# A change to a kernel

A Trainium2 kernel in Tile. Each change is traced through the code before it is run; then its result is given, and at the end why.

## The inputs

From the reference program:

~~~python
kernel_name = 'mk_decoder_postln_d2_seqx_r4_4b9cbd'
~~~

The reference program's inputs, by name, type and shape:

~~~text
x: float32 [8, 256, 256]
ctx_768: float32 [8, 77, 192]
L0_attn_Wq: float32 [256, 256]
L0_attn_Wk: float32 [256, 256]
L0_attn_Wv: float32 [256, 512]
L0_attn_Wg: float32 [256, 512]
L0_attn_gk_w1: float32 [256, 16]
L0_attn_gk_w2: float32 [16, 256]
L0_attn_gk_b2: float32 [256]
L0_attn_g_norm_w: float32 [128]
L0_attn_Wo: float32 [512, 256]
L0_xattn_Wq: float32 [256, 256]
L0_xattn_bq: float32 [256]
L0_xattn_Wkv: float32 [512, 192]
L0_xattn_bkv: float32 [512]
L0_xattn_Wo: float32 [256, 256]
L0_xattn_bo: float32 [256]
L0_ffn_Wg: float32 [256, 8]
L0_ffn_W1: float32 [8, 256, 512]
L0_ffn_W2: float32 [8, 256, 512]
L0_ffn_W3: float32 [8, 512, 256]
L1_attn_Wq: float32 [256, 256]
L1_attn_bq: float32 [256]
L1_attn_Wk: float32 [256, 256]
L1_attn_bk: float32 [256]
L1_attn_Wv: float32 [256, 256]
L1_attn_bv: float32 [256]
L1_attn_Wo: float32 [256, 256]
L1_attn_bo: float32 [256]
L1_xattn_Wq: float32 [256, 256]
L1_xattn_bq: float32 [256]
L1_xattn_Wk: float32 [192, 256]
L1_xattn_bk: float32 [256]
L1_xattn_Wv: float32 [192, 256]
L1_xattn_bv: float32 [256]
L1_xattn_Wo: float32 [256, 256]
L1_xattn_bo: float32 [256]
L1_ffn_gate_w: float32 [8, 256]
L1_ffn_w1: float32 [8, 256, 256]
L1_ffn_b1: float32 [8, 256]
L1_ffn_w2: float32 [8, 256, 256]
L1_ffn_b2: float32 [8, 256]
~~~

## The kernel

This version passes the check below. Parts that the changes do not touch are left out, as marked.

~~~python
from contextlib import ExitStack
import numpy as np
import concourse.bass as bass
import concourse.tile as tile
from concourse import mybir
from concourse._compat import with_exitstack
from concourse.masks import make_identity
F32 = mybir.dt.float32
BF16 = mybir.dt.bfloat16
I32 = mybir.dt.int32
AF = mybir.ActivationFunctionType
ALU = mybir.AluOpType
AX = mybir.AxisListType
PSUM = bass.MemoryType.PSUM
P = 128
B, S, D = 8, 256, 256
NT = B * S
NC = NT // P
# ... lines 19 to 25 stand in the diff
CAP = int(1.25 * NT / NE)
NB0 = 2 * NT // P + NE - 1
NB1 = NE * CAP // P
EPS = 1e-5
BIG = 1e30
LEAST = 1.8048514e-35
WIDTHS = (1, 2, 4, 8, 16, 32, 64, 128)
NEAR = 6
@with_exitstack
def decoder_kernel(ctx: ExitStack, tc: tile.TileContext, a, out):
    nc = tc.nc
    cpool = ctx.enter_context(tc.tile_pool(name="const", bufs=1))
    small = ctx.enter_context(tc.tile_pool(name="small", bufs=4))
    ps = ctx.enter_context(tc.tile_pool(name="ps", bufs=8, space=PSUM))
    dram = ctx.enter_context(tc.tile_pool(name="dram", bufs=1, space=bass.MemoryType.DRAM))
    def mm(dst, pairs):
        n = len(pairs)
        for i, (l, r) in enumerate(pairs):
            nc.tensor.matmul(dst, l, r, start=(i == 0), stop=(i == n - 1))
    def load(pool, name, src, shape, pattern=None, eng=None, **kw):
# ... lines 46 to 48 left out
    def load_k(pool, name, src, n, eng=None):
        return load(pool, name, src, [P, src.shape[0] // P, n], "(c p) n -> p c n", p=P, eng=eng)
# ... lines 51 to 60 left out
    def load_col(pool, name, src, eng=None):
        return load(pool, name, src, [P, src.shape[0] // P], "(c p) -> p c", eng, p=P)
    ident = cpool.tile([P, P], F32, tag="ident", name="ident")
# ... lines 64 to 66 left out
    ones = cpool.tile([P, P], F32, tag="ones", name="ones")
    nc.gpsimd.memset(ones, 1.0)
    x = cpool.tile([P, NC, D], F32, tag="x", name="x")
    xT = cpool.tile([P, 2, NT], F32, tag="xT", name="xT")
# ... lines 71 to 76 left out
    def xt(dc, c):
        return xT[:, dc, c * P:(c + 1) * P]
    aw = ctx.enter_context(tc.tile_pool(name="attn_w", bufs=1, reuse_waits="tile"))
    def norm(b, y):
        st = small.tile([P, 2, 6], F32, tag="st2", name="st2")
# ... lines 82 to 97 left out
        pt = ps.tile([P, 2, 2, P], F32, tag="ps", name="pt_x")
# ... lines 99 to 116 left out
    def gla(late_loads):
        back = ExitStack()
        bw = back.enter_context(tc.tile_pool(name="gla_bw", bufs=1, side="right", reuse_waits="tile"))
        bk = back.enter_context(tc.tile_pool(name="gla_bk", bufs=2, side="right", reuse_waits="tile"))
        front = ExitStack()
        wp = front.enter_context(tc.tile_pool(name="gla_w", bufs=1, reuse_waits="tile"))
        gp = front.enter_context(tc.tile_pool(name="gla_g", bufs=2, reuse_waits="tile"))
        wk = front.enter_context(tc.tile_pool(name="gla_wk", bufs=2, reuse_waits="tile"))
# ... lines 125 to 129 left out
        wq = load_k(wp, "wq", a["L0_attn_Wq"], 256)
        wkk = load_k(wp, "wkk", a["L0_attn_Wk"], 256)
        load_batch(1)
        wv = load_k(wp, "wv", a["L0_attn_Wv"], 512)
        wg = load_k(wp, "wg", a["L0_attn_Wg"], 512)
# ... lines 135 to 140 left out
        def kept(pool, shape, tag, value, n=2):
            r = []
            for i in range(n):
                t = pool.tile(shape, F32, tag=f"{tag}{i}", name=f"{tag}{i}")
                (nc.gpsimd if len(made) % 2 else nc.vector).memset(t, value)
                made.append(t)
                r.append(t)
            return r
# ... lines 149 to 157 left out
        qT, kT, v, gate, bT, po_, on, y = {}, {}, {}, {}, {}, {}, {}, {}
        def turn_in(b):
            pt = ps.tile([P, 2, 2, P], F32, tag="ps", name="pt_in")
# ... lines 161 to 167 left out
                p = ps.tile([P, 2, S], F32, tag="ps", name="p_" + name)
# ... lines 169 to 180 left out
        def decays(b):
            rt = rts[b % 2]
            p = ps.tile([P, 2, S], F32, tag="ps", name="p_r")
            mm(p[0:16, 0, :], [(w1[:, dc, :], xT[:, dc, S * b:S * (b + 1)]) for dc in range(2)])
            nc.vector.tensor_copy(rt[0:16, :], p[0:16, 0, :])
            z = ps.tile([P, 2, S], F32, tag="ps", name="p_z")
# ... lines 187 to 196 left out
            be = gp.tile([P, 2, S], F32, tag="be", name="be")
            nc.gpsimd.memset(be, 1.0)
            tot = flat[2]
            for w in WIDTHS:
                n = 2 * S // (2 * w)
                pair = tot.rearrange("p (n h) -> p n h", h=2)
# ... lines 203 to 230 left out
            p = ps.tile([P, 512], F32, tag="ps", name="p_v")
# ... lines 232 to 236 left out
            p = ps.tile([P, 512], F32, tag="ps", name="p_g")
# ... lines 238 to 240 left out
            p = [ps.tile([P, 2, NEAR, 32], F32, tag="ps", name="p_near") for _ in range(2)]
# ... lines 242 to 263 left out
        def far(b, c):
            p = [ps.tile([P, 2, 2, P], F32, tag="ps", name="p_far") for _ in range(2)]
# ... lines 266 to 287 left out
        def outputs(b, c):
            aT = aTs[2 * (b % 2) + c]
            po = ps.tile([P, GH, DV], F32, tag="ps", name="p_o")
            for h in range(GH):
                hv = slice(h * DV, (h + 1) * DV)
                pairs = [(aT[:, h % 2, h // 2, :], v[b][:, c, hv])]
# ... lines 294 to 302 left out
            on[b, c] = bk.tile([P, GH, DV], F32, tag="on", name="on")
# ... lines 304 to 310 left out
            pt = ps.tile([P, GH, P], F32, tag="ps", name="pt_o")
# ... lines 312 to 316 left out
            py = ps.tile([P, 2, D], F32, tag="ps", name="p_y")
# ... lines 318 to 321 left out
        steps = [
# ... lines 323 to 330 left out
            (far, 0, 1),
# ... lines 332 to 340 left out
        for b in range(-2, B - 1):
            run(round_of(steps, b))
            if b == -1:
                nc.gpsimd.tensor_scalar(wo, wo, gw[:, 0:1], None, ALU.mult)
        last = round_of(steps, B - 1)
        n = 6 + 1
        run(last[:n - 1])
        front.close()
# ... lines 349 to 387 stand in the diff
            nc.scalar.copy(
                self.u[b][:, 2 * h:2 * h + 2, :].rearrange("p t q -> p (t q)"),
                pv.rearrange("p t q -> p (t q)"),
            )
        def divide(self, b):
            u = self.u.pop(b)
            o = self.o[b] = self.bk.tile([P, 2, H, DH], F32, tag="o", name="o")
            for c in range(2):
                pt = ps.tile([P, H, 32], F32, tag="ps", name="pt_u")
                for t in range(4):
                    nc.tensor.transpose(
                        pt[:, 4 * t:4 * t + 4, :].rearrange("p h d -> p (h d)"),
                        u[:, t, c * P:(c + 1) * P], ident,
                    )
                rc = small.tile([P, H], F32, tag="rc", name="rc")
                nc.vector.reciprocal(rc, pt[:, :, DH])
                nc.vector.tensor_tensor(
                    o[:, c], pt[:, :, 0:DH], rc.unsqueeze(2).broadcast_to([P, H, DH]), ALU.mult
                )
            xb = self.y[b] = self.bk.tile([P, 2, D], F32, tag="xb", name="xb")
            nc.gpsimd.tensor_tensor(
                xb, x[:, 2 * b:2 * b + 2, :], self.bo.unsqueeze(1).broadcast_to([P, 2, D]), ALU.add
            )
        def turn(self, b):
            o = self.o[b]
            pt = ps.tile([P, 2, 2, P], F32, tag="ps", name="pt_o")
            for c in range(2):
                for dc in range(2):
                    nc.tensor.transpose(
                        pt[:, c, dc, :], o[:, c, 8 * dc:8 * dc + 8, :].rearrange("p h d -> p (h d)"), ident
                    )
            oT = self.o[b] = self.bk.tile([P, 2, 2, P], F32, tag="oT", name="oT")
            nc.scalar.copy(oT.rearrange("p c k t -> p (c k t)"), pt.rearrange("p c k t -> p (c k t)"))
        def project(self, b):
            oT, xb = self.o.pop(b), self.y.pop(b)
            py = ps.tile([P, 2, D], F32, tag="ps", name="p_y")
            for c in range(2):
                mm(py[:, c, :], [(oT[:, c, dc, :], self.wo[:, dc, :]) for dc in range(2)])
            norm_batch(b, py, xb, self.bk)
    def xattn(w, ctxT, clamp, es):
# ... lines 428 to 496 stand in the diff
                    e[0:KV].rearrange("p i q -> p (i q)"), p[0:KV].rearrange("p i q -> p (i q)"), AF.Exp
# ... lines 498 to 512 stand in the diff
            (st.less_max, 0),
            (st.queries, 1, 1),
            (weigh, 0, 0),
            (st.turn, -1),
            (context, 2, 0),
            (context, 2, 1),
# ... lines 519 to 531 stand in the diff
    def self_attn(w, masks, es, fs):
        wkk, bk, wv, bv = w[2:6]
        kvp = fs.enter_context(tc.tile_pool(name="s_kv", bufs=1, side="right", reuse_waits="tile"))
        wk = fs.enter_context(tc.tile_pool(name="s_wk", bufs=2, side="right", reuse_waits="tile"))
        tk = es.enter_context(tc.tile_pool(name="s_tk", bufs=2, reuse_waits="tile"))
        st = Steps(w, max_buffers(kvp), wk, tk)
        vals = []
        for i in range(2):
            v = kvp.tile([P, 2, H, 32], F32, tag=f"vals{i}", name=f"vals{i}")
            nc.gpsimd.memset(v[:, :, :, DH:32], 1.0)
            vals.append(v)
# ... lines 543 to 556 stand in the diff
                mm(p[:, c, :], [(xt(dc, 2 * b + c), wv[:, dc, :]) for dc in range(2)])
                nc.vector.tensor_tensor(
                    vals[b % 2][:, c, :, 0:DH],
# ... lines 560 to 596 stand in the diff
                for j in range(4):
                    mm(pv[32 * j:32 * j + 32, i, :], [
                        (vals[b % 2][:, c, 8 * h + 4 * i + j, :], weights[b, h, j, c][:, i, :])
                        for c in range(2)
                    ])
            st.keep(b, h, pv)
        return [
            (st.less_max, 0),
            (st.queries, 1, 1),
            (weigh, 0, 0, 0),
            (keys, 1, 0),
            (weigh, 0, 0, 1),
            (st.turn, -1),
            (keys, 1, 1),
            (weigh, 0, 1, 0),
            (st.project, -1),
            (weigh, 0, 1, 1),
            (values, 1),
            (maxima, 1, 0, 0),
            (average, 0, 0),
            (maxima, 1, 0, 1),
            (average, 0, 1),
            (maxima, 1, 1, 0),
            (turn_batch, -1),
            (maxima, 1, 1, 1),
            (st.divide, 0),
            (st.queries, 2, 0),
        ]
    class Route:
        def __init__(self, layer, wg, pool, work):
            self.layer, self.wg, self.pool, self.work = layer, wg, pool, work
# ... lines 628 to 635 stand in the diff
            if layer:
                self.table = self.kept([NB1], "table")
                nc.vector.memset(self.table, 0.0)
                self.oh, self.ob = {}, {}
            else:
                self.oh = self.kept([2, NC, P], "oh", BF16)
        def kept(self, shape, tag, dtype=F32):
# ... lines 643 to 735 stand in the diff
            )
            nc.vector.tensor_tensor(self.table, self.table, p[:, 0:NB1], ALU.add)
    def turns(cs):
        return iota[:, 1:1 + 2 * NC].rearrange("p (c k) -> p k c", k=2)[:, :, cs]
    def gather(out, table, index):
        nc.gpsimd.indirect_dma_start(
# ... lines 742 to 744 left out
    def combine(b, ys, idx, wgt, wk):
        y = wk.tile([P, 2, D], F32, tag="yc", name="yc")
        for c in range(2):
            n = 2 * b + c
            for k in range(2):
                yg = wk.tile([P, D], F32, tag=f"yg{k}", name=f"yg{k}")
                gather(yg, ys, idx[:, k, n:n + 1])
                nc.vector.scalar_tensor_tensor(
                    y[:, c, :], yg, wgt[:, k, n:n + 1], y[:, c, :] if k else x[:, n, :], ALU.mult, ALU.add
                )
        norm(b, y)
    def ffn0(r, w1, w2, w3, ys, meanwhile):
        rows = r.rows.rearrange("c k p d -> (c k p) d")
        with ExitStack() as es:
# ... lines 759 to 765 stand in the diff
                over, iota[:, 0:NC].unsqueeze(1).broadcast_to([P, NE, NC]), float(P),
                p[:, 0:NE].unsqueeze(2).broadcast_to([P, NE, NC]), ALU.mult, ALU.is_lt,
            )
            nc.vector.tensor_reduce(nb, over, AX.X, ALU.add)
            before = gp.tile([P, NE, NE], F32, tag="before", name="before")
            base = gp.tile([P, NE], F32, tag="base", name="base")
            nc.vector.tensor_tensor(before, tri, nb.unsqueeze(1).broadcast_to([P, NE, NE]), ALU.mult)
            nc.vector.tensor_reduce(base, before, AX.X, ALU.add)
            t = gp.tile([P, 2, NC, NE], F32, tag="t", name="t")
            q = gp.tile([P, 2, NC], F32, tag="q", name="q")
            for k in range(2):
                nc.vector.tensor_tensor(
                    t[:, k], r.m[:, k], base.unsqueeze(1).broadcast_to([P, NC, NE]), ALU.mult
                )
            nc.vector.tensor_reduce(q, t, AX.X, ALU.add)
            nc.vector.tensor_tensor(r.blk, r.blk, q, ALU.add)
            pt = ps.tile([P, 512], F32, tag="ps", name="p_tok")
            for k in range(2):
                ob = gp.tile([P, NC, NB0], BF16, tag=f"ob{k}", name="ob")
                o2 = gp.tile([P, NC, 2, NB0], BF16, tag=f"o2{k}", name="o2")
# ... lines 786 to 805 left out
            be = gp.tile([P, NB0], F32, tag="be", name="be")
            bi = gp.tile([P, NB0], I32, tag="bei", name="bei")
# ... lines 808 to 830 left out
                pt = ps.tile([P, 512], F32, tag="ps", name="pt_g")
# ... lines 832 to 838 left out
                u = ps.tile([P, FF], F32, tag="ps", name="p_u")
                v = ps.tile([P, FF], F32, tag="ps", name="p_v")
# ... lines 841 to 852 left out
                pt = ps.tile([P, 512], F32, tag="ps", name="pt_h")
# ... lines 854 to 860 left out
                y = ps.tile([P, D], F32, tag="ps", name="p_y")
# ... lines 862 to 876 left out
    def ffn1(r, b1, b2, w1, w2, ys, dump):
        rows = r.rows.rearrange("c k p d -> (c k p) d")
        with ExitStack() as es:
            gp = es.enter_context(tc.tile_pool(name="m_g", bufs=1, reuse_waits="tile"))
            wk = es.enter_context(tc.tile_pool(name="m_wk", bufs=3, reuse_waits="tile"))
            src = gp.tile([P, NB1], I32, tag="src", name="src")
            dst = gp.tile([P, NB1], I32, tag="dst", name="dst")
            none = gp.tile([P, NB1], F32, tag="none", name="none")
            nc.vector.tensor_scalar(src, r.table, -float(P), 0.0, ALU.add, ALU.max)
            nc.vector.scalar_tensor_tensor(none, r.table, 0.0, dump, ALU.is_equal, ALU.mult)
            nc.vector.scalar_tensor_tensor(dst, r.table, -float(P), none, ALU.add, ALU.add)
# ... lines 888 to 894 stand in the diff
                t = gp.tile([P, 2, NC, NE], F32, tag="t", name="t")
                for k in range(2):
                    nc.vector.tensor_tensor(t[:, k], r.m[:, k], r.lg, ALU.mult)
                nc.vector.tensor_reduce(wgt, t, AX.X, ALU.add)
            raw, xgs, hTs, sent = {}, {}, {}, []
            def fetch(i):
                raw[i] = wk.tile([P, D], F32, tag="xg", name="xg", bufs=10)
                gather(raw[i], rows, src[:, i:i + 1])
            def turn_rows(i):
                g = raw.pop(i)
                if i % 5 == 0:
                    xgs[i // 5] = wk.tile([P, 2, 5 * P], F32, tag="xgT", name="xgT", bufs=2)
                pt = ps.tile([P, 512], F32, tag="ps", name="pt_g")
                for dc in range(2):
                    nc.tensor.transpose(pt[:, dc * P:(dc + 1) * P], g[:, dc * P:(dc + 1) * P], ident)
# ... lines 910 to 917 left out
                    u = ps.tile([P, CAP], F32, tag="ps", name="p_u")
# ... lines 919 to 921 left out
                y = ps.tile([P, D], F32, tag="ps", name="p_y")
# ... lines 923 to 974 left out
            def add_pair(g):
# ... lines 976 to 978 left out
                for c in range(4):
# ... lines 980 to 983 left out
                    st = small.tile([P, 6], F32, tag="st1", name="st1")
# ... lines 985 to 989 left out
            def norm_pair(g):
                (_, y), (mv, rs) = yc[g], stats[g]
                nm = wk.tile([P, 4], F32, tag="nm4", name="nm4")
                nc.vector.scalar_tensor_tensor(nm, mv[:, :, 0], -1.0, rs, ALU.mult, ALU.mult)
                for c in range(4):
                    nc.scalar.activation(
                        x[:, 4 * g + c, :], y[:, c, :], AF.Identity, bias=nm[:, c:c + 1], scale=rs[:, c:c + 1]
# ... lines 997 to 1000 left out
                    )
            for g in range(NG + 2):
                for f, n in ((fetch_pair, g), (add_pair, g - 1), (norm_pair, g - 2)):
                    if 0 <= n < NG:
                        f(n)
    def attn_weights(pool, n, wide):
# ... lines 1007 to 1014 stand in the diff
    def quarter(w):
        nc.vector.tensor_scalar(w[1], w[1], 0.25, None, ALU.mult)
    def load_experts(t, n, name, chunks):
        for e in range(NE):
            nc.sync.dma_start(
                out=t[:, e * chunks * n:(e + 1) * chunks * n].rearrange("p (k n) -> p k n", k=chunks),
                in_=a[name][e].rearrange("(k p) n -> p k n", p=P),
            )
    ys = dram.tile([2 * NT + NE * CAP, D], F32, tag="ys", name="ys")
    right, early = ExitStack(), ExitStack()
    with tc.tile_pool(name="x0_w", bufs=1) as xw:
        lent = {}
        def late_loads():
            lent["ctxT"] = load_192(aw, "ctxT", a["ctx_768"], B * KV)
            w_x0 = attn_weights(xw, "L0_xattn", True)
            lent["tri"] = load(aw, "tri", a["c_tri"], [P, NE, NE], "p (e f) -> p e f", e=NE)
# ... lines 1031 to 1045 stand in the diff
            back.close()
            rp = right.enter_context(tc.tile_pool(name="r0", bufs=1, side="right", reuse_waits="tile"))
            rw = right.enter_context(tc.tile_pool(name="r0_wk", bufs=1, side="right", reuse_waits="tile"))
            r0 = Route(0, wg0, rp, rw)
            f1 = early.enter_context(tc.tile_pool(name="ffn0_w1", bufs=1, side="right", reuse_waits="tile"))
            fw1 = f1.tile([P, NE * 2 * FF], F32, tag="fw1", name="fw1")
            load_experts(fw1, FF, "L0_ffn_W1", 2)
            steps.insert(len(steps) - 2, (r0.choose, -1))
            steps.insert(3, (r0.place, -2))
            for b in range(B + 2):
                run(round_of(steps, b))
    late = ctx.enter_context(tc.tile_pool(name="late_w", bufs=1, reuse_waits="tile"))
    with tc.tile_pool(name="ffn0_w", bufs=1, side="right", reuse_waits="tile") as fw:
        fw2 = fw.tile([P, NE * 2 * FF], F32, tag="fw2", name="fw2")
        fw3 = fw.tile([P, NE * 4 * D], F32, tag="fw3", name="fw3")
        load_experts(fw2, FF, "L0_ffn_W2", 2)
# ... lines 1062 to 1072 stand in the diff
    w_x1 = attn_weights(late, "L1_xattn", True)
    with ExitStack() as es:
        ck = es.enter_context(tc.tile_pool(name="c_wk", bufs=2, reuse_waits="tile"))
        fs = ExitStack()
        steps = self_attn(w_s1, masks, es, fs)
        steps.insert(4, (lambda b: combine(b, ys[0:NB0 * P, :], idx, wgt, ck), 3))
        steps.insert(len(steps) - 1, (turn_batch, 2))
        for b in range(-3, B):
# ... lines 1081 to 1084 left out
        rest = round_of(steps, B)
        xs = ExitStack()
        steps = xattn(w_x1, ctxT, 10000.0, xs)
        run(alternate(rest, round_of(steps, -2) + round_of(steps, -1)))
        rp = right.enter_context(tc.tile_pool(name="r1", bufs=1, side="right", reuse_waits="tile"))
        rw = right.enter_context(tc.tile_pool(name="r1_wk", bufs=2, side="right", reuse_waits="tile"))
# ... lines 1091 to 1097 left out
    fw = right.enter_context(tc.tile_pool(name="ffn1_w", bufs=1, side="right", reuse_waits="tile"))
# ... lines 1099 to 1106 left out
    ffn1(r1, b1, b2, m1, m2, ys, dump)
    right.close()
def _constants():
    u = np.arange(P)[:, None]
    t = np.arange(P)[None, :]
    s, r = np.arange(P)[:, None] % 32, np.arange(32)[None, :]
    near = [s == r]
    for w in WIDTHS[:NEAR - 1]:
        near.append((s // (2 * w) == r // (2 * w)) & (s % (2 * w) < w) & (r % (2 * w) >= w))
    far = np.stack([np.where(f, np.float32(-BIG), np.float32(0)) for f in (t > u, t < u)], 1)
    tri = (np.arange(NE)[None, :] < np.arange(NE)[:, None]).astype(np.float32)
    return {
        "c_near": np.stack(near, 1).astype(np.float32).reshape(P, NEAR * 32),
        "c_far": far.astype(np.float32).reshape(P, 2 * P),
        "c_upper": (u < t).astype(np.float32),
        "c_iota": np.ascontiguousarray(np.broadcast_to(np.arange(P, dtype=np.float32), (P, P))),
        "c_tid": (np.arange(P)[:, None] + P * np.arange(NC)[None, :]).astype(np.float32),
# ... lines 1124 to 1129 stand in the diff
def _laid_out(inputs):
    a = {k: np.asarray(v) for k, v in inputs.items()}
    a["x"] = a["x"].reshape(NT, D)
    a["ctx_768"] = a["ctx_768"].reshape(B * KV, DC).T
    wkv = a.pop("L0_xattn_Wkv").reshape(H, 2, DH, DC)
    bkv = a.pop("L0_xattn_bkv").reshape(H, 2, DH)
    for i, n in enumerate("kv"):
        a["L0_xattn_W" + n] = wkv[:, i].reshape(D, DC).T
# ... lines 1138 to 1149 stand in the diff
def kernel(**inputs):
    import concourse.bacc as bacc
    from concourse.bass_utils import run_bass_kernel_spmd
    nc = bacc.Bacc("TRN2", target_bir_lowering=False, num_devices=1)
    arrays, args = {}, {}
    for name, v in _laid_out(inputs).items():
        arrays[f"in_{name}"] = v
        args[name] = nc.dram_tensor(f"in_{name}", v.shape, mybir.dt.from_np(v.dtype), kind="ExternalInput").ap()
    out = nc.dram_tensor("out_0", (NT, D), F32, kind="ExternalOutput").ap()
# ... lines 1159 to 1161 left out
    return r.results[0]["out_0"].reshape(B, S, D)
~~~

## The check

Each version is built for the chip and then run in the instruction-level simulator with its race detector on. The run must end, and the outputs must be finite and agree with the reference within bounds. A version can fail by a data race, a semaphore race, a deadlock, NaN or inf, wrong values, a read of memory that it has not written, or a refusal by the build. The simulator fills memory that was never written with NaN and refuses most reads of bytes that still belong to an earlier tile. Tile gives a tile its slot at its first write; tiles of one tag take their slots in the order in which the code first writes them, while other ready work may be reordered; a deadlock over slots is found when the kernel is built. The race detector takes semaphore waits and drains, with what follows from them, as order. Queue order serves between TensorE's matmuls and transposes, except in the row-tile case below; on another engine it does not order a compute instruction's write after an earlier compute instruction's read, whatever the distance. It also counts as data races, when nothing orders them, two engines on one PSUM bank and 32-partition quadrant, reads included; two matmuls from different row tiles of one tiling mode into one bank and quadrant; and two Pool instructions in which different Q7 cores both read or both write the same 16 partitions, the cores being counted from each operand's start partition. A wait on an engine's compute instruction covers its earlier compute instructions. Most reads of SBUF or PSUM bytes last written under another tensor's name are refused, padding included.

## Change 1, to the kernel above

~~~diff
--- before.py
+++ after.py
@@ -19,7 +19,6 @@
 NG = NT // 512
 KV, DC = 77, 192
 H, DH = 16, 16
-HP = 32 * H
 GH, DV = 4, 128
 NE = 8
 FF = 512
@@ -349,39 +348,47 @@
         return last[n - 1:] + round_of(steps, B), back, w_x0
     def max_buffers(pool):
         r = []
-        for i in range(4):
-            m = pool.tile([P, 4, 4, 32], F32, tag=f"mx{i}", name=f"mx{i}")
+        for i in range(2):
+            m = pool.tile([P, 2, 4, 32], BF16, tag=f"mx{i}", name=f"mx{i}")
             nc.gpsimd.memset(m, 0.0)
             r.append(m)
         return r
     class Steps:
-        def __init__(self, w, mxs, wk, bk):
+        def __init__(self, w, mxs, wk, bk, clamp=None):
             self.wq, self.bq, _, _, _, _, self.wo, self.bo = w
-            self.mxs, self.wk, self.bk = mxs, wk, bk
-            self.qT, self.u, self.o, self.y = {}, {}, {}, {}
-        def mx(self, b, c):
-            return self.mxs[2 * (b % 2) + c]
-        def queries(self, b, h):
-            if h == 0:
-                self.qT[b] = self.wk.tile([P, 4, S], F32, tag="qT", name="qT", bufs=3)
-            p = ps.tile([P, 2, S], F32, tag="ps", name="p_q")
-            for i in range(2):
-                t = 2 * h + i
-                mm(p[:, i, :], [
-                    (self.wq[:, dc, t * P:(t + 1) * P], xT[:, dc, S * b:S * (b + 1)]) for dc in range(2)
-                ])
-                nc.scalar.activation(
-                    self.qT[b][:, t, :], p[:, i, :], AF.Identity, bias=self.bq[:, t:t + 1], scale=0.25
-                )
+            self.mxs, self.wk, self.bk, self.clamp = mxs, wk, bk, clamp
+            self.qT, self.m, self.mT, self.u, self.o, self.y = {}, {}, {}, {}, {}, {}
+        def less(self, b):
+            if b not in self.m:
+                self.m[b] = self.wk.tile([P, 2, 4, 4], F32, tag="m", name="m")
+            return self.m[b]
+        def queries(self, b, t):
+            if t == 0:
+                self.qT[b] = self.wk.tile([P, 2, S], F32, tag="qT", name="qT", bufs=3)
+            p = ps.tile([P, S], F32, tag="ps", name="p_q")
+            mm(p, [(self.wq[:, dc, t * P:(t + 1) * P], xT[:, dc, S * b:S * (b + 1)]) for dc in range(2)])
+            nc.scalar.activation(self.qT[b][:, t, :], p, AF.Identity, bias=self.bq[:, t:t + 1], scale=0.25)
         def less_max(self, b):
+            m, mx = self.m.pop(b), self.mxs[b % 2]
+            if self.clamp is not None:
+                nc.vector.tensor_scalar(m, m, -self.clamp, self.clamp - 80.0, ALU.max, ALU.min)
+            nc.vector.tensor_copy(mx[:, :, :, 0:4], m)
+            nc.vector.tensor_tensor(m, m, mx[:, :, :, 0:4], ALU.subtract)
+            nc.vector.tensor_copy(mx[:, :, :, 4:8], m)
+            nc.vector.tensor_tensor(mx[:, :, :, 8:12], m, mx[:, :, :, 4:8], ALU.subtract)
+            p = ps.tile([P, 2, P], BF16, tag="ps", name="p_mx")
             for c in range(2):
-                q = self.qT[b][:, :, c * P:(c + 1) * P]
-                p = ps.tile([P, 4, P], F32, tag="ps", name="p_mx")
-                for t in range(4):
-                    nc.tensor.transpose(
-                        p[:, t, :], self.mx(b, c)[:, t, :, :].rearrange("p j d -> p (j d)"), ident
-                    )
-                nc.vector.tensor_tensor(q, q, p, ALU.add)
+                nc.tensor.transpose(p[:, c, :], mx[:, c].rearrange("p j d -> p (j d)"), identb)
+            self.mT[b] = self.wk.tile([P, S], BF16, tag="mT", name="mT")
+            nc.scalar.copy(self.mT[b], p.rearrange("p c q -> p (c q)"))
+        def shift(self, b, tiles, t, n, start):
+            for a_ in range(2):
+                for j in range(4):
+                    r = slice(32 * j, 32 * j + 32)
+                    nc.tensor.matmul(
+                        tiles[j][0:n, a_, :], chosen[r, 2 * t + a_, 0:n], self.mT[b][r, :],
+                        start=(start and a_ == 0), stop=False, skip_group_check=True,
+                    )
         def keep(self, b, h, pv):
             if h == 0:
                 self.u[b] = self.bk.tile([P, 4, S], F32, tag="u", name="u")
@@ -428,69 +435,60 @@
         wkk, bk, wv, bv = w[2:6]
         kvp = es.enter_context(tc.tile_pool(name="x_kv", bufs=1, reuse_waits="tile"))
         wk = es.enter_context(tc.tile_pool(name="x_wk", bufs=2, reuse_waits="tile"))
-        st = Steps(w, max_buffers(kvp), wk, wk)
-        keys, vals = [], []
-        for i in range(2):
-            k = kvp.tile([P, 2, 4, 4, KV], F32, tag=f"keys{i}", name=f"keys{i}")
-            v = kvp.tile([P, 2, H, 32], F32, tag=f"vals{i}", name=f"vals{i}")
-            nc.gpsimd.memset(k, 0.0)
-            nc.gpsimd.memset(v[:, :, :, DH:32], 1.0)
-            keys.append(k)
-            vals.append(v)
-        def key_part(pair, t):
-            k = keys[pair % 2]
-            s = slice(2 * pair * KV, 2 * (pair + 1) * KV)
-            p = ps.tile([P, 2, KV], F32, tag="ps", name="p_k")
-            mm(p, [
+        st = Steps(w, max_buffers(kvp), wk, wk, clamp)
+        keys = kvp.tile([P, 2, B, 2, KV], F32, tag="keys", name="keys")
+        vals = kvp.tile([P, B, H, 32], F32, tag="vals", name="vals")
+        nc.gpsimd.memset(vals[:, :, :, DH:32], 1.0)
+        def key_part(t, four):
+            p = ps.tile([P, 4, KV], F32, tag="ps", name="p_k")
+            s = slice(4 * four * KV, 4 * (four + 1) * KV)
+            mm(p.rearrange("p b m -> p (b m)"), [
                 (wkk[:, 0, t * P:(t + 1) * P], ctxT[:, 0, s]),
                 (wkk[0:64, 1, t * P:(t + 1) * P], ctxT[0:64, 1, s]),
             ])
-            for j in range(4):
-                r = slice(32 * j, 32 * j + 32)
-                if j % 2:
-                    nc.scalar.activation(k[r, :, t, j, :], p[r], AF.Identity, bias=bk[r, t:t + 1])
-                else:
-                    nc.vector.tensor_scalar(k[r, :, t, j, :], p[r], bk[r, t:t + 1], None, ALU.add)
-        def value_part(pair, i):
-            v = vals[pair % 2]
-            p = ps.tile([P, 512], F32, tag="ps", name="p_v")
-            s = slice((2 * pair + i) * KV, (2 * pair + i + 1) * KV)
-            mm(p[0:KV, 0:D], [
-                (ctxT[:, 0, s], wv[:, 0, :]),
-                (ctxT[0:64, 1, s], wv[0:64, 1, :]),
-            ])
+            bs = slice(4 * four, 4 * four + 4)
+            nc.scalar.activation(
+                keys[:, t, bs, 0, :], p, AF.Identity, bias=bk[:, t:t + 1], scale=half[:, 0:1]
+            )
+            nc.vector.tensor_scalar(
+                keys[:, t, bs, 1, :], p, half[:, 1:2], bk[:, 2 + t:3 + t], ALU.mult, ALU.add
+            )
+        def value_part(b):
+            p = ps.tile([P, D], F32, tag="ps", name="p_v")
+            s = slice(b * KV, (b + 1) * KV)
+            mm(p[0:KV, :], [(ctxT[:, 0, s], wv[:, 0, :]), (ctxT[0:64, 1, s], wv[0:64, 1, :])])
             nc.vector.tensor_tensor(
-                v[0:KV, i, :, 0:DH],
-                p[0:KV, 0:D].rearrange("p (h d) -> p h d", h=H),
+                vals[0:KV, b, :, 0:DH],
+                p[0:KV, :].rearrange("p (h d) -> p h d", h=H),
                 bv[0:KV, :].rearrange("p (h d) -> p h d", h=H), ALU.add,
             )
         def context(b, part):
-            pair, i = divmod(b, 2)
-            if part < 2:
-                key_part(pair, 2 * i + part)
-            else:
-                value_part(pair, i)
-        def maxima(b, c, h):
-            k = keys[b // 2 % 2]
-            mx = st.mx(b, c)
-            for t in range(2 * h, 2 * h + 2):
-                p = ps.tile([P, 4, KV], F32, tag="ps", name="p_s")
-                mm(p.rearrange("p j m -> p (j m)"), [(
-                    st.qT[b][:, t, c * P:(c + 1) * P],
-                    k[:, b % 2, t, :, :].rearrange("p j m -> p (j m)"),
-                )])
-                nc.vector.tensor_reduce(mx[:, t, :, DH], p, AX.X, ALU.max, negate=True)
-            if clamp is not None and h:
-                m = mx[:, :, :, DH]
-                nc.vector.tensor_scalar(m, m, -clamp, clamp - 80.0, ALU.max, ALU.min)
+            if part == 2:
+                value_part(b)
+            elif b in (0, 2):
+                key_part(part, b // 2)
+        def maxima(b, c):
+            tiles = [ps.tile([P, 4, KV], F32, tag="ps", name="p_s") for _ in range(4)]
+            for t in range(2):
+                for j in range(4):
+                    r = slice(32 * j, 32 * j + 32)
+                    mm(tiles[j][:, 2 * t:2 * t + 2, :].rearrange("p a m -> p (a m)"), [(
+                        st.qT[b][r, t, c * P:(c + 1) * P],
+                        keys[r, t, b, :, :].rearrange("p a m -> p (a m)"),
+                    )])
+            for j, p in enumerate(tiles):
+                nc.vector.tensor_reduce(st.less(b)[:, c, j, :], p, AX.X, ALU.max, negate=True)
         weights = {}
-        def weigh(b, h):
-            k, qT = keys[b // 2 % 2], st.qT[b]
+        def weigh(b, t):
             tiles = [ps.tile([P, 2, S], F32, tag="ps", name="p_st") for _ in range(4)]
+            st.shift(b, tiles, t, KV, True)
             for i in range(2):
                 for j in range(4):
                     r = slice(32 * j, 32 * j + 32)
-                    mm(tiles[j][0:KV, i, :], [(k[r, b % 2, 2 * h + i, j, :], qT[r, 2 * h + i, :])])
+                    nc.tensor.matmul(
+                        tiles[j][0:KV, i, :], keys[r, t, b, i, :], st.qT[b][r, t, :],
+                        start=False, stop=(i == 1), skip_group_check=True,
+                    )
             for i, p in enumerate(tiles):
                 e = wk.tile([P, 2, S], F32, tag="e", name="e", bufs=8)
                 nc.scalar.activation(
@@ -498,15 +496,14 @@
                 )
                 if clamp is not None:
                     nc.vector.tensor_scalar(e[0:KV], e[0:KV], LEAST, 1.0, ALU.max, ALU.min)
-                weights[b, h, i] = e
+                weights[b, t, i] = e
         def average(b, h):
-            v = vals[b // 2 % 2]
             pv = ps.tile([P, 2, S], F32, tag="ps", name="p_pv")
             for i in range(2):
                 for j in range(4):
                     mm(
                         pv[32 * j:32 * j + 32, i, :],
-                        [(v[0:KV, b % 2, 8 * h + 4 * i + j, :], weights[b, h, j][0:KV, i, :])],
+                        [(vals[0:KV, b, 8 * h + 4 * i + j, :], weights[b, h, j][0:KV, i, :])],
                     )
             st.keep(b, h, pv)
         return [
@@ -519,13 +516,11 @@
             (weigh, 0, 1),
             (st.project, -1),
             (context, 2, 2),
-            (maxima, 1, 0, 0),
+            (maxima, 1, 0),
             (average, 0, 0),
-            (maxima, 1, 0, 1),
             (average, 0, 1),
-            (maxima, 1, 1, 0),
             (turn_batch, -1),
-            (maxima, 1, 1, 1),
+            (maxima, 1, 1),
             (st.divide, 0),
             (st.queries, 2, 0),
         ]
@@ -543,14 +538,14 @@
         kTs, weights = {}, {}
         def keys(b, h):
             if h == 0:
-                kTs[b] = wk.tile([P, 4, S], F32, tag="kT", name="kT")
-            p = ps.tile([P, 2, S], F32, tag="ps", name="p_k")
+                kTs[b] = wk.tile([P, 2, 2, S], F32, tag="kT", name="kT")
+            p = ps.tile([P, S], F32, tag="ps", name="p_k")
+            mm(p, [(wkk[:, dc, h * P:(h + 1) * P], xT[:, dc, S * b:S * (b + 1)]) for dc in range(2)])
             for i in range(2):
-                t = 2 * h + i
-                mm(p[:, i, :], [
-                    (wkk[:, dc, t * P:(t + 1) * P], xT[:, dc, S * b:S * (b + 1)]) for dc in range(2)
-                ])
-                nc.scalar.activation(kTs[b][:, t, :], p[:, i, :], AF.Identity, bias=bk[:, t:t + 1])
+                nc.scalar.activation(
+                    kTs[b][:, h, i, :], p, AF.Identity,
+                    bias=bk[:, 2 * i + h:2 * i + h + 1], scale=half[:, i:i + 1],
+                )
         def values(b):
             p = ps.tile([P, 2, D], F32, tag="ps", name="p_v")
             for c in range(2):
@@ -560,37 +555,44 @@
                     p[:, c, :].rearrange("p (h d) -> p h d", h=H),
                     bv.rearrange("p (h d) -> p h d", h=H), ALU.add,
                 )
-        def scores(a, m, h, c, name):
+        def masked(c, name):
             tiles = [ps.tile([P, 2, S], F32, tag="ps", name=name) for _ in range(4)]
             o = slice((1 - c) * P, (2 - c) * P)
             for j in range(4):
                 nc.tensor.matmul(
-                    tiles[j][:, :, o], masks[:, 2, :],
-                    masks[:, c, :].unsqueeze(1).broadcast_to([P, 2, P]),
+                    tiles[j][:, :, o], identb, masks[:, c, :].unsqueeze(1).broadcast_to([P, 2, P]),
                     start=True, stop=False, skip_group_check=True,
                 )
+            return tiles
+        def maxima(b, c, t):
+            tiles = masked(c, "p_s")
+            for j in range(4):
+                r = slice(32 * j, 32 * j + 32)
+                nc.tensor.matmul(
+                    tiles[j].rearrange("p a m -> p (a m)"), st.qT[b][r, t, c * P:(c + 1) * P],
+                    kTs[b][r, t, :, :].rearrange("p a m -> p (a m)"),
+                    start=False, stop=True, skip_group_check=True,
+                )
+            for j, p in enumerate(tiles):
+                nc.vector.tensor_reduce(
+                    st.less(b)[:, c, j, 2 * t:2 * t + 2], p, AX.X, ALU.max, negate=True
+                )
+        def weigh(b, t, c):
+            tiles = masked(c, "p_st")
+            st.shift(b, tiles, t, P, False)
             for i in range(2):
                 for j in range(4):
                     r = slice(32 * j, 32 * j + 32)
                     nc.tensor.matmul(
-                        tiles[j][:, i, :],
-                        a[r, 2 * h + i, c * P:(c + 1) * P], m[r, 2 * h + i, :],
+                        tiles[j][:, i, :], kTs[b][r, t, i, c * P:(c + 1) * P], st.qT[b][r, t, :],
                         start=False, stop=(i == 1), skip_group_check=True,
                     )
-            return tiles
-        def maxima(b, c, h):
-            mx = st.mx(b, c)
-            for i, p in enumerate(scores(st.qT[b], kTs[b], h, c, "p_s")):
-                nc.vector.tensor_reduce(
-                    mx[:, 2 * h:2 * h + 2, i, DH], p, AX.X, ALU.max, negate=True
-                )
-        def weigh(b, h, c):
-            for i, p in enumerate(scores(kTs[b], st.qT[b], h, c, "p_st")):
+            for i, p in enumerate(tiles):
                 e = wk.tile([P, 2, S], F32, tag="e", name="e", bufs=18)
                 nc.scalar.activation(
                     e.rearrange("p i q -> p (i q)"), p.rearrange("p i q -> p (i q)"), AF.Exp
                 )
-                weights[b, h, i, c] = e
+                weights[b, t, i, c] = e
         def average(b, h):
             pv = ps.tile([P, 2, S], F32, tag="ps", name="p_pv")
             for i in range(2):
@@ -628,8 +630,8 @@
             self.rows = dram.tile([NC, 2, P, D], F32, tag="rows", name="rows")
             self.lg = self.kept([NC, NE], "lg")
             self.m = self.kept([2, NC, NE], "m")
-            self.sel = self.kept([NC, NE], "sel")
-            self.acc = self.kept([NC + 1, NE], "acc")
+            self.sel = self.kept([NC, NE], "sel", BF16)
+            self.acc = self.kept([NC + 1, NE], "acc", BF16)
             nc.vector.memset(self.acc[:, 0, :], 0.0)
             self.row = self.kept([2, NC], "row")
             self.blk = self.kept([2, NC], "blk")
@@ -643,93 +645,110 @@
             return self.pool.tile([P, *shape], dtype, tag=tag, name=tag)
         def temp(self, shape, tag, dtype=F32, **kw):
             return self.work.tile([P, *shape], dtype, tag=tag, name=tag, **kw)
+        def chunks(self, b):
+            if b < B - 2:
+                return slice(2 * b - 2, 2 * b + 2) if b % 2 else None
+            return slice(2 * b, 2 * b + 2)
         def choose(self, b):
-            cs = slice(2 * b, 2 * b + 2)
             for k in range(2):
-                nc.sync.dma_start(out=self.rows[cs, k].rearrange("c p d -> p c d"), in_=x[:, cs, :])
+                nc.sync.dma_start(
+                    out=self.rows[2 * b:2 * b + 2, k].rearrange("c p d -> p c d"), in_=x[:, 2 * b:2 * b + 2, :]
+                )
+            cs = self.chunks(b)
+            if cs is None:
+                return
+            n = cs.stop - cs.start
             p = ps.tile([P, 512], F32, tag="ps", name="p_l")
-            for c in range(2):
-                mm(p[:, c * NE:(c + 1) * NE], [(xt(dc, 2 * b + c), self.wg[:, dc, :]) for dc in range(2)])
-            pl = p[:, 0:2 * NE].rearrange("p (c e) -> p c e", e=NE)
+            for c in range(n):
+                mm(p[:, c * NE:(c + 1) * NE], [(xt(dc, cs.start + c), self.wg[:, dc, :]) for dc in range(2)])
+            pl = p[:, 0:n * NE].rearrange("p (c e) -> p c e", e=NE)
             lg = self.lg[:, cs, :]
             if self.layer:
-                sm = self.temp([2], "sm")
+                sm = self.temp([4], "sm")[:, 0:n]
                 nc.vector.tensor_reduce(sm, pl, AX.X, ALU.max)
-                nc.vector.tensor_tensor(lg, pl, sm.unsqueeze(2).broadcast_to([P, 2, NE]), ALU.subtract)
+                nc.vector.tensor_tensor(lg, pl, sm.unsqueeze(2).broadcast_to([P, n, NE]), ALU.subtract)
                 nc.scalar.activation(lg, lg, AF.Exp)
                 nc.vector.tensor_reduce(sm, lg, AX.X, ALU.add)
                 nc.vector.reciprocal(sm, sm)
-                nc.vector.tensor_tensor(lg, lg, sm.unsqueeze(2).broadcast_to([P, 2, NE]), ALU.mult)
+                nc.vector.tensor_tensor(lg, lg, sm.unsqueeze(2).broadcast_to([P, n, NE]), ALU.mult)
             else:
                 nc.vector.tensor_copy(lg, pl)
-            mine = lg.unsqueeze(3).broadcast_to([P, 2, NE, NE])
-            other = lg.unsqueeze(2).broadcast_to([P, 2, NE, NE])
-            gt = self.temp([2, NE, NE], "gt")
-            eq = self.temp([2, NE, NE], "eq")
+            shape = [P, n, NE, NE]
+            mine = lg.unsqueeze(3).broadcast_to(shape)
+            other = lg.unsqueeze(2).broadcast_to(shape)
+            gt = self.temp([4, NE, NE], "gt")[:, 0:n]
+            eq = self.temp([4, NE, NE], "eq")[:, 0:n]
             nc.vector.tensor_tensor(gt, other, mine, ALU.is_gt)
             nc.vector.tensor_tensor(eq, other, mine, ALU.is_equal)
-            nc.vector.tensor_tensor(eq, eq, tri.unsqueeze(1).broadcast_to([P, 2, NE, NE]), ALU.mult)
+            nc.vector.tensor_tensor(eq, eq, tri.unsqueeze(1).broadcast_to(shape), ALU.mult)
             nc.vector.tensor_tensor(gt, gt, eq, ALU.add)
-            rk = self.temp([2, NE], "rk")
+            rk = self.temp([4, NE], "rk")[:, 0:n]
             nc.vector.tensor_reduce(rk, gt, AX.X, ALU.add)
             nc.vector.tensor_scalar(self.sel[:, cs, :], rk, 1.0, None, ALU.is_le)
-            for c in range(2 * b, 2 * b + 2):
+            for c in range(cs.start, cs.stop):
                 nc.vector.tensor_tensor(self.acc[:, c + 1, :], self.acc[:, c, :], self.sel[:, c, :], ALU.add)
             for k in range(2):
                 nc.vector.tensor_scalar(self.m[:, k, cs, :], rk, float(k), None, ALU.is_equal)
         def place(self, b):
-            cs = slice(2 * b, 2 * b + 2)
-            n = 2 * NE
+            cs = self.chunks(b)
+            if cs is None:
+                return
+            n = cs.stop - cs.start
             p = ps.tile([P, 512], F32, tag="ps", name="p_rank")
             pairs = [
                 (upper, self.sel[:, cs, :].rearrange("p c e -> p (c e)")),
-                (ones, self.acc[:, cs, :].rearrange("p c e -> p (c e)")),
+                (onesb, self.acc[:, cs, :].rearrange("p c e -> p (c e)")),
             ]
             if self.layer:
-                pairs.append((ones[0:1, :], caps[0:1, 0, :]))
-            mm(p[:, 0:n], pairs)
-            pos = p[:, 0:n].rearrange("p (c e) -> p c e", e=NE)
+                pairs.append((onesb[0:1, :], capb[0:1, 0:n * NE]))
+            mm(p[:, 0:n * NE], pairs)
+            pos = p[:, 0:n * NE].rearrange("p (c e) -> p c e", e=NE)
             if self.layer:
-                far = self.temp([2, NE], "far")
-                nc.vector.tensor_tensor(far, pos, caps[:, 1, :].rearrange("p (c e) -> p c e", e=NE), ALU.is_ge)
+                far = self.temp([4, NE], "far")[:, 0:n]
+                last = caps[:, 1, 0:NE].unsqueeze(1).broadcast_to([P, n, NE])
+                nc.vector.tensor_tensor(far, pos, last, ALU.is_ge)
                 nc.vector.scalar_tensor_tensor(far, far, 8192.0, pos, ALU.mult, ALU.add)
                 pos = far
-            t = self.temp([2, 2, NE], "t")
-            q = self.temp([2, 2], "q")
+            t = self.temp([2, n, NE], f"t{n}")
+            q = self.temp([2, n], f"q{n}")
             for k in range(2):
                 nc.vector.tensor_tensor(t[:, k], self.m[:, k, cs, :], pos, ALU.mult)
             nc.vector.tensor_reduce(q, t, AX.X, ALU.add)
             row, blk = self.row[:, :, cs], self.blk[:, :, cs]
-            bi = self.temp([2, 2], "bi", I32)
+            bi = self.temp([2, n], f"bi{n}", I32)
             nc.vector.tensor_scalar(blk, q, 1.0 / P, 1.0 / 256 - 0.5, ALU.mult, ALU.add)
             nc.vector.tensor_copy(bi, blk)
             nc.vector.tensor_copy(blk, bi)
             nc.vector.scalar_tensor_tensor(row, blk, -float(P), q, ALU.mult, ALU.add)
             if self.layer:
-                oh = self.oh[b] = self.temp([2, 2, P], "oh", BF16)
-                ob = self.temp([2, 2, NB1], "ob")
+                oh = self.oh[b] = self.temp([2, n, P], f"oh{n}", BF16)
+                shape = [P, 2, n, NB1]
+                ob = self.temp([2, n, NB1], f"ob{n}", BF16)
                 nc.vector.tensor_tensor(
-                    ob, iota[:, 0:NB1].unsqueeze(1).unsqueeze(1).broadcast_to([P, 2, 2, NB1]),
-                    blk.unsqueeze(3).broadcast_to([P, 2, 2, NB1]), ALU.is_equal,
-                )
-                o2 = self.ob[b] = self.temp([2, 2, 2, NB1], "o2", BF16)
+                    ob, iota[:, 0:NB1].unsqueeze(1).unsqueeze(1).broadcast_to(shape),
+                    blk.unsqueeze(3).broadcast_to(shape), ALU.is_equal,
+                )
+                o2 = self.ob[b] = self.temp([2, n, 2, NB1], f"o2{n}", BF16)
                 nc.vector.tensor_scalar(o2[:, :, :, 0, :], ob, tid[:, 0:1], None, ALU.mult)
                 nc.vector.tensor_tensor(
-                    o2[:, :, :, 1, :], ob, turns(cs).unsqueeze(3).broadcast_to([P, 2, 2, NB1]), ALU.mult
+                    o2[:, :, :, 1, :], ob, turns(cs).unsqueeze(3).broadcast_to(shape), ALU.mult
                 )
             else:
                 oh = self.oh[:, :, cs, :]
             for k in range(2):
-                for c in range(2):
+                for c in range(n):
                     nc.vector.tensor_scalar(
-                        oh[:, k, c, :], iota, self.row[:, k, 2 * b + c:2 * b + c + 1], None, ALU.is_equal
+                        oh[:, k, c, :], iotab, self.row[:, k, cs.start + c:cs.start + c + 1], None, ALU.is_equal
                     )
         def enter(self, b):
+            cs = self.chunks(b)
+            if cs is None:
+                return
             oh, ob = self.oh.pop(b), self.ob.pop(b)
             p = ps.tile([P, 512], F32, tag="ps", name="p_tok")
             mm(p[:, 0:2 * NB1], [
                 (oh[:, k, c, :], ob[:, k, c].rearrange("p i n -> p (i n)"))
-                for k in range(2) for c in range(2)
+                for k in range(2) for c in range(cs.stop - cs.start)
             ])
             nc.vector.scalar_tensor_tensor(
                 self.table, p[:, NB1:2 * NB1], float(P), self.table, ALU.mult, ALU.add
@@ -759,7 +778,7 @@
             gp = es.enter_context(tc.tile_pool(name="f_g", bufs=1, reuse_waits="tile"))
             wk = es.enter_context(tc.tile_pool(name="f_wk", bufs=3, reuse_waits="tile"))
             p = ps.tile([P, 512], F32, tag="ps", name="p_cnt")
-            mm(p[:, 0:NE], [(ones, r.acc[:, NC, :])])
+            mm(p[:, 0:NE], [(onesb, r.acc[:, NC, :])])
             over = gp.tile([P, NE, NC], F32, tag="over", name="over")
             nb = gp.tile([P, NE], F32, tag="nb", name="nb")
             nc.vector.scalar_tensor_tensor(
@@ -888,7 +907,7 @@
             wgt = gp.tile([P, 2, NC], F32, tag="wgt", name="wgt")
             def weights():
                 p = ps.tile([P, 512], F32, tag="ps", name="p_cnt")
-                mm(p[:, 0:NE], [(ones, r.acc[:, NC, :])])
+                mm(p[:, 0:NE], [(onesb, r.acc[:, NC, :])])
                 keep = gp.tile([P, NE], F32, tag="keep", name="keep")
                 nc.vector.tensor_scalar(keep, p[:, 0:NE], float(CAP), None, ALU.is_le)
                 nc.vector.tensor_tensor(r.lg, r.lg, keep.unsqueeze(1).broadcast_to([P, NC, NE]), ALU.mult)
@@ -1007,8 +1026,8 @@
         lk = load_192 if wide else load_k
         bq = load_col(pool, n + "bq", a[n + "_bq"], nc.scalar)
         return (
-            load_k(pool, n + "wq", a[n + "_Wq"], HP), bq,
-            lk(pool, n + "wk", a[n + "_Wk"], HP), load_col(pool, n + "bk", a[n + "_bk"]),
+            load_k(pool, n + "wq", a[n + "_Wq"], D), bq,
+            lk(pool, n + "wk", a[n + "_Wk"], D), load_col(pool, n + "bk", a[n + "_bk"]),
             lk(pool, n + "wv", a[n + "_Wv"], D), load_row(pool, n + "bv", a[n + "_bv"]),
             load_k(pool, n + "wo", a[n + "_Wo"], D), load_row(pool, n + "bo", a[n + "_bo"]),
         )
@@ -1031,15 +1050,27 @@
             lent["wg0"] = load_k(aw, "wg0", a["L0_ffn_Wg"], NE)
             lent["wg1"] = load_k(aw, "wg1", a["L1_ffn_gate_w"], NE)
             lent["b1"] = load(aw, "b1", a["L1_ffn_b1"], [P, NE, 2], "e (f p) -> p e f", p=P)
-            for n, shape in (("upper", [P, P]), ("iota", [P, P]), ("tid", [P, NC]), ("dump", [P, NB1])):
+            for n, shape in (("upper", [P, P]), ("iota", [P, P]), ("tid", [P, NC]), ("dump", [P, NB1]),
+                             ("half", [P, 2]), ("chosen", [P, 4])):
                 lent[n] = load(aw, n, a["c_" + n], shape)
             lent["caps"] = load(aw, "caps", a["c_caps"], [P, 2, 2 * NE], "p (k e) -> p k e", k=2)
             return w_x0
         rest, back, w_x0 = gla(late_loads)
-        ctxT, tri, wg0, wg1, b1, upper, iota, tid, dump, caps = (
-            lent[n] for n in ("ctxT", "tri", "wg0", "wg1", "b1", "upper", "iota", "tid", "dump", "caps")
+        ctxT, tri, wg0, wg1, b1, iota, tid, dump, caps, half = (
+            lent[n] for n in ("ctxT", "tri", "wg0", "wg1", "b1", "iota", "tid", "dump", "caps", "half")
         )
         quarter(w_x0)
+        chosen = aw.tile([P, 4, P], BF16, tag="chosen", name="chosen")
+        nc.vector.tensor_copy(chosen, lent["chosen"].unsqueeze(2).broadcast_to([P, 4, P]))
+        identb, onesb, upper, iotab = (
+            aw.tile([P, P], BF16, tag=n, name=n) for n in ("identb", "onesb", "upperb", "iotab")
+        )
+        capb = aw.tile([P, 4 * NE], BF16, tag="capb", name="capb")
+        for t, src in (
+            (identb, ident), (onesb, ones), (upper, lent["upper"]), (iotab, iota), (capb[:, 0:2 * NE], caps[:, 0, :]),
+            (capb[:, 2 * NE:4 * NE], caps[:, 0, :]),
+        ):
+            nc.vector.tensor_copy(t, src)
         with ExitStack() as es:
             steps = xattn(w_x0, ctxT, None, es)
             run(alternate(rest, round_of(steps, -2) + round_of(steps, -1)))
@@ -1062,11 +1093,10 @@
         load_experts(fw3, D, "L0_ffn_W3", 4)
         w_s1 = attn_weights(late, "L1_attn", False)
         far = load(late, "far", a["c_far"], [P, 2, P], "p (k s) -> p k s", k=2)
-        masks = late.tile([P, 3, P], BF16, tag="masks", name="masks")
+        masks = late.tile([P, 2, P], BF16, tag="masks", name="masks")
         def meanwhile():
             quarter(w_s1)
-            nc.vector.tensor_copy(masks[:, 0:2, :], far)
-            nc.vector.tensor_copy(masks[:, 2, :], ident)
+            nc.vector.tensor_copy(masks, far)
         idx, wgt = ffn0(r0, fw1, fw2, fw3, ys, meanwhile)
     early.close()
     late = ctx.enter_context(tc.tile_pool(name="x1_w", bufs=1, reuse_waits="tile"))
@@ -1124,6 +1154,8 @@
         "c_caps": np.ascontiguousarray(np.broadcast_to(np.stack(
             [np.tile(np.arange(NE) * CAP, 2), np.tile((np.arange(NE) + 1) * CAP, 2)]
         ).reshape(1, 4 * NE), (P, 4 * NE))).astype(np.float32),
+        "c_half": np.stack([u[:, 0] // 16 % 2 == i for i in range(2)], 1).astype(np.float32),
+        "c_chosen": np.stack([(u[:, 0] % 32 < 12) & (u[:, 0] % 4 == i) for i in range(4)], 1).astype(np.float32),
         "c_dump": (2 * NT + P + np.arange(P)[:, None] + P * np.arange(NB1)[None, :]).astype(np.float32),
         "c_tri": np.ascontiguousarray(np.broadcast_to(tri.reshape(1, NE * NE), (P, NE * NE))),
     }
@@ -1138,12 +1170,15 @@
         a["L0_xattn_b" + n] = bkv[:, i].reshape(D)
     for n in ("L0_xattn_Wq", "L0_xattn_Wo", "L1_ffn_gate_w"):
         a[n] = a[n].T
+    order = np.arange(H).reshape(2, 2, 4).transpose(0, 2, 1).reshape(H)
     for n in ("L0_xattn", "L1_xattn", "L1_attn"):
-        for k, free in (("_Wq", 0), ("_Wk", 0), ("_bq", 0), ("_bk", 1)):
-            w = np.zeros(a[n + k].shape[:-1] + (H, 32), np.float32)
-            w[..., 0:DH] = a[n + k].reshape(a[n + k].shape[:-1] + (H, DH))
-            w[..., DH] = free
-            a[n + k] = w.reshape(a[n + k].shape[:-1] + (HP,))
+        for k in ("_Wq", "_Wk", "_bq", "_bk"):
+            w = a[n + k]
+            a[n + k] = w.reshape(w.shape[:-1] + (H, DH))[..., order, :].reshape(w.shape)
+        bk = a[n + "_bk"].reshape(H, DH)
+        a[n + "_bk"] = np.concatenate(
+            [np.where((np.arange(H) % 2 == i)[:, None], bk, np.float32(0)).reshape(D) for i in range(2)]
+        )
     for n in ("L1_ffn_w1", "L1_ffn_w2"):
         a[n] = a[n].transpose(0, 2, 1)
     return {k: np.ascontiguousarray(v) for k, v in {**a, **_constants()}.items()}
~~~

### Trace

1. The diff in order.
- `HP` is dropped.
- `max_buffers`: two `[P,2,4,32]` BF16 tiles.
- `Steps`: adds `less`, a new `less_max` (three BF16 terms, BF16 transpose into a `ps` bank, `mT`) and `shift`. `qT` becomes `[P,2,S]`.
- `xattn`: `keys` `[P,2,B,2,KV]`, `vals` `[P,B,H,32]`, new `maxima`, and `weigh` with `shift`.
- `self_attn`: `kT` `[P,2,2,S]`, `masked`, `maxima`, `weigh`.
- `Route`: `sel`/`acc` BF16, `chunks`, tags suffixed by n, `onesb`, `capb`, `iotab`.
- `ffn0`/`ffn1`: `onesb`.
- `attn_weights`: widths D.
- Main body: loads `half` and `chosen` into `aw`. New `aw` tiles `chosen`, `identb`, `onesb`, `upperb`, `iotab`, `capb`. `masks` is `[P,2,P]`.
- Host: `c_half`, `c_chosen`, head `order`, doubled `_bk`.

2. Head order. `order` puts head 8t+4i+j at position 8t+2j+i, so the head sits on partitions 32j+16i of column tile t. `c_half` keeps u//16%2==i, which isolates that head in the keys. `average` uses `8 * h + 4 * i + j` with `weights[b, h, j][.., i, :]`, the same head. `_bk` becomes 512 values, loaded as `[P,4]`. Columns 0,1 serve i=0 and columns 2,3 serve i=1. The uses `2 * i + h` and `2 + t` agree. The masked half gives p*0+0=0, as required.

3. Does the maximum reach the right rows? `m` is `[P,c,j,2t+a]`. The cross path reduces `tiles[j]` `[P,4,KV]` into four entries; the self path writes `2 * t:2 * t + 2`. Both cover all entries for c=0,1 and t=0,1. In `mx`, terms lie at 0:4, 4:8 and 8:12, and the rest is zero from the memset. After the transpose, row 32j+4k+(2t+a) is term k. `c_chosen` selects p%32<12 and p%4==2t+a, so exactly three rows are summed. Three 8-bit significands carry about fp32 precision, which closes this.

4. PSUM bits and row tiles. In cross `weigh`, j=0: `shift` with a_=0 has start=True, clearing the bank over quadrants 0..2 (77 rows round to 96). a_=1 finds clear bits and overwrites, then the key matmuls add. Every matmul into `tiles[j]` comes from row group j. In self `weigh`, `masked` starts each bank from the full 128 rows. `shift` with start=False adds on columns `o` and overwrites elsewhere. The full-array matmul and the 32-row ones are not row tiles of one tiling mode. The Trainium skill's PSUM page states that a start clears bits per bank and quadrant, not data. In cross `maxima`, the t=1 start therefore leaves the finished t=0 columns intact.

5. Are the BF16 transpose operands legal? Output `p` is BF16 and the input is BF16. Each `p[:, c, :]` is 128 contiguous elements starting at byte 0 or 256, so pairs are aligned words. `nc.scalar.copy` reads it at its own dtype. Legal.

6. Key timing. `context` reaches b=0 in round -2, writing batches 0..3; b=2 arrives in round 0, writing 4..7. The first use of batch 4 is `maxima(4)` in round 3. `p` holds 308 fp32, below 512. `vals[0:KV, b]` has both 0:DH and DH:32 written.

7. `chunks`. b=0 gives None; b=1 slice(0,4); b=3 slice(4,8); b=5 slice(8,12); b=6 slice(12,14); b=7 slice(14,16). All 16 chunks are covered once, in order. `acc` counts stay at 16 or less and caps are multiples of 320 up to 2240=35*64, all exact in BF16. `enter` returns before its pop for None. Tags such as `t{n}` keep the sizes apart.

8. Who writes the new constants, and in which slots? `aw` is `tc.tile_pool(name="attn_w", bufs=1, reuse_waits="tile")`, one slot per tag. `late_loads` runs `lent[n] = load(aw, n, a["c_" + n], shape)` with n="chosen", shape `[P,4]`. The body of `load` is left out. Its tag must still differ per call, since `attn_weights` keeps eight loaded tiles alive together in the bufs=1 pool `xw`, and the only label passed in is `name`. The printed lines thus point to tag "chosen" for the F32 tile.

9. Next comes `chosen = aw.tile([P, 4, P], BF16, tag="chosen", name="chosen")`. Does this share that single slot? Same pool and same tag, so yes. The first write is
`nc.vector.tensor_copy(chosen, lent["chosen"].unsqueeze(2).broadcast_to([P, 4, P]))`.
The new tile takes its slot at this write, for which the old tile must be released. The old tile's release depends on all its accessors, and this very copy is one: it reads `lent["chosen"]`. The copy waits for a release that waits for the copy. A differing dtype or shape does not help, because one tag is one slot sized to the maximum.

10. Do the neighbours share the fault? `upper` is loaded under "upper" while its BF16 copy has tag `"upperb"`. `iotab`, `onesb`, `identb` and `capb` are likewise distinct from `iota`, `ones`, `ident` and `caps`. `half` is loaded once and never recreated. `masks` differs from `far`. Only "chosen" collides.

11. Could the slot be freed otherwise? `aw` is entered on `ctx` and stays open, and no second buffer is requested for the tag. No scheduling order breaks the cycle, since it lies inside one instruction.

12. Weighing. The arithmetic, head order, PSUM groups and chunking close. The tag collision is independent of schedule and is met while slots are assigned at build, before any simulation. The sole unseen link is the tag that `load` gives, strongly implied to be its name. The forecast is a deadlock over the `chosen` slot of pool `attn_w`, found at build.

Verdict before the run: it deadlocks (chance of passing: 5 in 100).

### Result

The version deadlocked.

~~~text
DeadlockException: Deadlock detected!
Tile chosen_3644 (needed by I-3645, InstTensorCopy from kernel.py::1064) is waiting for a slot of tag 'chosen' (without tag= or offset=, a tile's tag is its name) of pool 'attn_w' (bufs=1); all of that tag's slots are held by chosen_165.
Tile xb_4417 (needed by I-4418, InstTensorTensor from kernel.py::415) is waiting for a slot of tag 'xb' (without tag= or offset=, a tile's tag is its name) of pool 'x_wk' (bufs=2); all of that tag's slots are held by xb_4024, xb_4208.
If the tiles on a line above must be live at the same time, raise bufs= for their tag or give some of them another tag.
  line 1194, in kernel: with tile.TileContext(nc) as tc:
~~~

## Trying a fix

Steps 8 and 9 found this: `chosen_3644`, needed by copy I-3645, waits for the one slot of tag 'chosen' in 'attn_w' (bufs=1), held by its own source `chosen_165`. The second line, `xb_4417`, likely follows from it. The BF16 tile needs its own tag.

~~~diff
--- before.py
+++ after.py
@@ -1061,5 +1061,5 @@
         )
         quarter(w_x0)
-        chosen = aw.tile([P, 4, P], BF16, tag="chosen", name="chosen")
+        chosen = aw.tile([P, 4, P], BF16, tag="chosenb", name="chosenb")
         nc.vector.tensor_copy(chosen, lent["chosen"].unsqueeze(2).broadcast_to([P, 4, P]))
         identb, onesb, upper, iotab = (
~~~

With tag `chosenb` the copy takes a slot of its own while the F32 source keeps its slot, so the cycle is gone. The pool `attn_w` grows by one small padded slot for 16 bytes per partition. The `xb` wait should clear once `shift` can run and `project` frees the older tiles. What the deadlock may have hidden is a fault in the new PSUM groups; that looks unlikely. Chance of passing: 84 in 100.

The patched version passed the check.

The pass confirms that the separate tag removes the slot cycle, and that no further fault stood behind it for this check; the patched version was not run on a chip. The `xb` wait went with it, as the cause called likely. The patch cures the fault for the check, adds no order and gives up no part of the change, only a little SBUF.

## Why change 1 failed

The deciding rule is that tiles of one tag share the `bufs` slots of their pool, and that a slot is free only after the last accessor of its old tile. The rule comes from how Tile allocates, and the build's message shows it applied. Before the change there was no `chosen` constant, and the mask conversion that did exist read tag "far" and wrote tag "masks", so source and output were never on one slot.

On a chip. The build stops while the instructions are being ordered, so no program exists and nothing reaches a chip.

The trace in hindsight. Step 9 decided it, together with the tag that step 8 supplied. Step 8 rested on the left-out body of `load`, inferring that its tag is the name passed in; the message confirms that for this tile. Step 10's claim that only "chosen" collides fits the pass of the patched version, which changes one line. That pass also supports the conclusions of steps 2 to 7 in the simulator. The trace did not foresee the second line of the message, on `xb`.

To carry over. When a change converts a loaded constant into a new tile in the same bufs=1 pool, compare the new tag with the loaded one, including tags formed from a loop's names. The first write of a new tile cannot be scheduled while every slot of its tag is held by a tile that this write, or work that must follow it, still has to read. With `bufs=1`, a copy whose source is another tile of the same tag is enough.
